# A change to a kernel

A Trainium2 kernel in raw Bass for eight cores. Each change is traced through the code before it is run; then its result is given, and at the end why.

## The inputs

From the reference program:

~~~python
kernel_name = 'mk_seq_preln_d1_jaxref_2048_c3ff24'
def setup_inputs(seed: int = 0):
    np.random.seed(seed)
    _w = jnp.asarray
    def _L0_attn_setup():
        import jax, jax.numpy as jnp
        import numpy as np
        EPS = 1e-06
        N_HEADS = 16
        D_NOPE = 128
        D_ROPE = 64
        def rmsnorm(x, g):
            xf = x.astype(jnp.float32)
            n = xf * jax.lax.rsqrt(jnp.mean(xf * xf, axis=-1, keepdims=True) + EPS)
            return n.astype(x.dtype) * g
        def rope(x):
            S, D = (x.shape[-2], x.shape[-1])
            freqs = 1.0 / 10000.0 ** (jnp.arange(0, D, 2, dtype=jnp.float32) / D)
            ang = jnp.arange(S, dtype=jnp.float32)[:, None] * freqs
            ang = jnp.repeat(ang, 2, axis=-1)
            cos, sin = (jnp.cos(ang), jnp.sin(ang))
            x2 = x.reshape(*x.shape[:-1], D // 2, 2)
            xr = jnp.stack([-x2[..., 1], x2[..., 0]], axis=-1).reshape(x.shape)
            return x * cos + xr * sin
        key = jax.random.key(seed)
        ks = jax.random.split(key, 9)
        def w(k, shape):
            return jax.random.normal(k, shape, dtype=jnp.float32) * shape[0] ** (-0.5)
        return {'x': jax.random.normal(ks[0], (2, 2048, 2048), dtype=jnp.float32), 'w_dq': w(ks[1], (2048, 512)), 'g_q': jnp.ones((512,), dtype=jnp.float32), 'w_uq': w(ks[2], (512, 3072)), 'w_dkv': w(ks[3], (2048, 512)), 'g_kv': jnp.ones((512,), dtype=jnp.float32), 'w_ukrope': w(ks[4], (2048, 64)), 'w_uv': w(ks[5], (512, 2048)), 'w_uknope': w(ks[6], (512, 2048)), 'w_o': w(ks[7], (2048, 2048))}
    _L0_attn_in = _L0_attn_setup()
    def _L0_ffn_setup():
        import jax, jax.numpy as jnp
        import numpy as np
        EPS = 1e-08
        def _quantize(w):
            gamma = jnp.mean(jnp.abs(w))
            return jnp.clip(jnp.round(w / (gamma + EPS)), -1.0, 1.0)
        def _bitlinear(x, w):
            return jnp.matmul(x, _quantize(w).T)
        key = jax.random.key(seed)
        k1, k2, k3, k4 = jax.random.split(key, 4)
        d, h = (2048, 5632)
        x = jax.random.normal(k1, (4, 2048, d), dtype=jnp.float32)
        w1 = jax.random.normal(k2, (h, d), dtype=jnp.float32)
        w2 = jax.random.normal(k3, (h, d), dtype=jnp.float32)
        w3 = jax.random.normal(k4, (d, h), dtype=jnp.float32)
        return {'x': x, 'w1': w1, 'w2': w2, 'w3': w3}
    _L0_ffn_in = _L0_ffn_setup()
    _d = {
        "L0_attn_x": _L0_attn_in["x"],
        "L0_attn_w_dq": _L0_attn_in["w_dq"],
        "L0_attn_g_q": _L0_attn_in["g_q"],
        "L0_attn_w_uq": _L0_attn_in["w_uq"],
        "L0_attn_w_dkv": _L0_attn_in["w_dkv"],
        "L0_attn_g_kv": _L0_attn_in["g_kv"],
        "L0_attn_w_ukrope": _L0_attn_in["w_ukrope"],
        "L0_attn_w_uv": _L0_attn_in["w_uv"],
        "L0_attn_w_uknope": _L0_attn_in["w_uknope"],
        "L0_attn_w_o": _L0_attn_in["w_o"],
        "L0_ffn_w1": _L0_ffn_in["w1"],
        "L0_ffn_w2": _L0_ffn_in["w2"],
        "L0_ffn_w3": _L0_ffn_in["w3"],
    }
    _x0 = _d["L0_attn_x"]
    _d["L0_attn_x"] = jax.random.normal(jax.random.fold_in(jax.random.key(seed), 1), (8, 2048, 2048), dtype=_x0.dtype)
    del _x0
    return _d
~~~

## The kernel

This version passes the check below. Parts that the changes do not touch are left out, as marked.

~~~python
from contextlib import ExitStack
import numpy as np
import ml_dtypes
import concourse.bass as bass
import concourse.mybir as mybir
from concourse.bass_utils import run_bass_kernel_spmd
F32 = mybir.dt.float32
BF16 = mybir.dt.bfloat16
AF = mybir.ActivationFunctionType
OP = mybir.AluOpType
AX = mybir.AxisListType
S, D, H, DN, DR, DQ, DKV, HD = 2048, 2048, 16, 128, 64, 512, 512, 5632
NT, KC, HC = S // 128, D // 128, HD // 128
NEG_MASK = -30000.0
QSCALE = float(1.0 / np.sqrt(np.float64(192.0)))
N_CORES = 8
NS = 8 * H
PW = 17 * 128
VW = 130
LW = 1088
TILES = [t for i in range(8) for t in (i, 15 - i)]
CHUNKS = [(m, r, h) for m in range(3) for r in range(HC) for h in range(2)]
ABS_LAT = 2
ABS_OUT = 4
_CACHE = {}
def _chunk_schedule():
    c = 0
    lat, att, out = {}, {}, {}
    for t in range(NT):
        lat[t] = list(range(c, c + ABS_LAT))
        c += ABS_LAT
    for s in range(NS):
        h, i = divmod(s, 8)
        if h < 15 and i in (1, 2, 3, 5, 6, 7):
            att[s] = [c]
            c += 1
    for n in range(14):
        out[n] = list(range(c, c + ABS_OUT))
        c += ABS_OUT
    return lat, att, out, c
LAT_ABS, ATT_ABS, OUT_ABS, N_EARLY = _chunk_schedule()
def _ffn_chunks():
    out, c = {}, N_EARLY
    for i in range(88):
        n = 2 if i % 5 == 4 else 1
        out[i] = [x for x in range(c, c + n) if x < len(CHUNKS)]
        c += n
    return out
FFN_ABS = _ffn_chunks()
def _b_slot(h, i):
    if h >= 15:
        return None
    if i in (0, 2):
        if h >= 12:
            return None
        return ("r", h // 4 + 1, 2 * (h % 4) + i // 2)
    j = {1: 0, 4: 1, 5: 2, 6: 3}.get(i)
    return None if j is None else ("v", h + 1, j)
def _a_slot(h, i):
    if h >= 15:
        return None
    return ("q" if i % 2 == 0 else "k", h + 1, i // 2)
def _slot_counts():
# ... lines 64 to 69 left out
    for s in range(NS):
        h, i = divmod(s, 8)
        if _a_slot(h, i):
            act[_a_slot(h, i)] = len(act) + 1
# ... lines 74 to 76 left out
SA, SD = _slot_counts()
def _rope_index(key):
    return 8 * key[1] + key[2]
def build():
    nc = bass.Bass("TRN2", target_bir_lowering=False,
                   dynamic_dma_scratch_size=8192)
    x_hbm = nc.dram_tensor("x", [S, D], F32, kind="ExternalInput")
    wlat_hbm = nc.dram_tensor("w_lat", [128, KC * LW], F32,
                              kind="ExternalInput")
    gq_hbm = nc.dram_tensor("g_q", [128, DQ], F32, kind="ExternalInput")
    gkv_hbm = nc.dram_tensor("g_kv", [128, DKV], F32, kind="ExternalInput")
    wh_hbm = nc.dram_tensor("w_head", [H, 128, 4 * 384], F32,
                            kind="ExternalInput")
    wr_hbm = nc.dram_tensor("w_rope", [4, 128, 4 * 256], F32,
                            kind="ExternalInput")
    wo_hbm = nc.dram_tensor("w_o", [D, D], F32, kind="ExternalInput")
    w_hbm = [nc.dram_tensor(n, [HD, D], F32, kind="ExternalInput")
             for n in ("w1_p", "w2_p", "w3_p")]
    idn_hbm = nc.dram_tensor("idn", [128, 128], BF16, kind="ExternalInput")
    mask_hbm = nc.dram_tensor("maskd", [128, 128], BF16, kind="ExternalInput")
    qc_hbm = nc.dram_tensor("q_c", [128, S], F32, kind="ExternalInput")
    qs_hbm = nc.dram_tensor("q_s", [128, S], F32, kind="ExternalInput")
    kc_hbm = nc.dram_tensor("k_c", [128, NT * 32], F32, kind="ExternalInput")
    ks_hbm = nc.dram_tensor("k_s", [128, NT * 32], F32, kind="ExternalInput")
    y_hbm = nc.dram_tensor("y", [S, D], F32, kind="ExternalOutput")
    xnew_hbm = nc.dram_tensor("x_new", [S, D], F32, kind="Internal")
    gsum_hbm = nc.dram_tensor("gsum", [128], F32, kind="Internal")
    wt_hbm = [nc.dram_tensor(n, [HC, 128, D], BF16, kind="Internal")
              for n in ("w1qT", "w2qT", "w3qT")]
    def sem(name):
        return nc.alloc_semaphore(name=name)
    place = [nc.sbuf_base + (-nc.sbuf_base) % 32]
    def sb(name, cols, dt, at=None):
        size = cols * (4 if dt == F32 else 2)
        if at is None:
            at = place[0]
            place[0] = at + size + (-size) % 32
        t = nc.alloc_sbuf_tensor_at(name, [128, cols], dt, offset=at)
        return t, at
# ... lines 116 to 122 left out
    idn_sb, _ = sb("idn_sb", 128, BF16)
# ... lines 124 to 127 left out
    L, _ = sb("L", 9 * 2048, BF16)
    cos_sb, cos_at = sb("cos_sb", 2048, F32)
    sin_sb, sin_at = sb("sin_sb", 2048, F32)
# ... lines 131 to 155 left out
    P = [P0, P1, P2]
    PT = [sb(f"PT{i}", PW, BF16)[0] for i in range(3)]
    assert place[0] <= nc.sbuf_usable_end, place[0]
    wlat, _ = sb("wlat", KC * LW, BF16, at=bb_at)
    at = bb_at + KC * LW * 2
    xT = [sb(f"xT{i}", 2048, BF16, at=at + 4096 * i)[0] for i in range(3)]
    at += 3 * 4096
    lt = [sb(f"lt{i}", 2048, BF16, at=at + 4096 * i)[0] for i in range(2)]
    at += 2 * 4096
    tok = [sb(f"tok{i}", 1152, BF16, at=at + 2304 * i)[0] for i in range(3)]
    assert at + 3 * 2304 <= bb_at + NT * 4096
    xs = [sb(f"xs{i}", 2048, F32, at=p_at + 8192 * i)[0] for i in range(3)]
    ktc, _ = sb("ktc", 512, F32, at=hd_at[2])
# ... lines 169 to 172 left out
    wo_at = ([cos_at, cos_at + 4096, sin_at, sin_at + 4096]
             + eo_at[0:2]
             + [L_at for L_at in range(main_at, main_at + 8 * 4096, 4096)]
             + eo_at[2:4])
    wo = [sb(f"wo{k}", 2048, BF16, at=wo_at[k])[0] for k in range(KC)]
    xo = [sb(f"xo{i}", 2048, F32, at=hd_at[i])[0] for i in range(4)]
    ot = [sb(f"ot{i}", 2048, BF16, at=wh_at + 4096 * i)[0] for i in range(3)]
    lo = [sb("lo0", 2048, BF16, at=p2_at)[0], sb("lo1", 2048, BF16, at=p_at)[0]]
    ps = nc.alloc_psum_tensor("ps", [128, 4096], F32)
    PP, PO = 6 * 512, 7 * 512
    s_c, s_i = sem("const"), sem("init")
    with nc.Block("init") as blk:
        @blk.sync
        def _(e):
            e.dma_start(idn_sb[:, :], idn_hbm.ap()).then_inc(s_c, 16)
            e.dma_start(mask_sb[:, :], mask_hbm.ap()).then_inc(s_c, 16)
            e.dma_start(ktc[:, :], kc_hbm.ap()).then_inc(s_c, 16)
            e.dma_start(kts[:, :], ks_hbm.ap()).then_inc(s_c, 16)
            e.dma_start(gq_sb[:, :], gq_hbm.ap()).then_inc(s_c, 16)
            e.dma_start(gkv_sb[:, :], gkv_hbm.ap()).then_inc(s_c, 16)
            e.wait_ge(s_c, 96)
        @blk.vector
        def _(e):
            e.memset(onesr[:, :], 1.0)
            e.memset(cst[:, 0:1], 1e-5)
            e.memset(cst[:, 1:2], 1e-6)
            for i in range(2):
                e.memset(vv[i][:, :], 1.0)
    s_x = [sem(f"x{i}") for i in range(3)]
    s_xT = [sem(f"xT{i}") for i in range(3)]
    s_L = [sem(f"L{i}") for i in range(4)]
    s_wl = [sem(f"wl{i}") for i in range(4)]
    s_wh = [sem(f"wh{i}") for i in range(2)]
    s_wr = [sem(f"wr{i}") for i in range(2)]
    s_cs = sem("cossin")
    s_bn, s_sd, s_nm = sem("bn"), sem("sd"), sem("nm")
    s_lat, s_rs, s_tok = sem("lat"), sem("rs"), sem("tok")
    s_g = [sem(f"g{i}") for i in range(2)]
    s_ga = sem("ga")
    s_sa, s_sd2 = sem("slot_act"), sem("slot_dve")
    s_ea, s_ed, s_rp = sem("evac_act"), sem("evac_dve"), sem("rope")
    s_qr = sem("qr")
    s_sA, s_sB, s_sC = sem("scA"), sem("scB"), sem("scC")
    s_mn, s_mC = sem("maxAB"), sem("maxC")
    s_eA, s_eB, s_eC = sem("expA"), sem("expB"), sem("expC")
    s_pt = [sem(f"pt{i}") for i in range(3)]
    s_pv, s_oe = sem("pv"), sem("oe")
    s_wo = sem("wo")
# ... lines 221 to 226 left out
    def chunk_src(c):
        m, r, hf = CHUNKS[c]
        return w_hbm[m].ap()[r * 128:(r + 1) * 128,
                             hf * 1024:(hf + 1) * 1024]
    with nc.Block("main") as blk:
        @blk.sync
        def _(e):
            def xload(t):
                if t >= 3:
                    e.wait_ge(s_nm, t - 2)
                e.dma_start(xs[t % 3][:, :],
                            x_hbm.ap()[t * 128:(t + 1) * 128, :]
                            ).then_inc(s_x[t % 3], 16)
            def gload(c):
                if c >= 2:
                    e.wait_ge(s_ga, c - 1)
                e.dma_start(gb[c % 2][:, :], chunk_src(c)
                            ).then_inc(s_g[c % 2], 16)
            def ltrans(t):
                e.wait_ge(s_tok, t + 1)
                if t >= 4:
                    e.wait_ge(s_L[t % 4], 16 * (t // 4))
                e.dma_start_transpose(
                    L[:, :].rearrange("p (a b) -> p a b", b=2048)
                    [:, :, t * 128:(t + 1) * 128],
                    tok[t % 3][:, :]).then_inc(s_L[t % 4], 16)
            for t in range(3):
                xload(t)
            e.dma_start(cos_sb[:, :], qc_hbm.ap()).then_inc(s_cs, 16)
            e.dma_start(sin_sb[:, :], qs_hbm.ap()).then_inc(s_cs, 16)
            for c in LAT_ABS[0]:
                gload(c)
            for t in range(NT):
                e.wait_ge(s_nm, t + 1)
                if t >= 3:
                    e.wait_ge(s_lat, t - 2)
                e.dma_start_transpose(
                    xT[t % 3][:, :].rearrange("p (a b) -> p a b", b=128),
                    lt[t % 2][:, :]).then_inc(s_xT[t % 3], 16)
                if t + 3 < NT:
                    xload(t + 3)
                if t >= 2:
                    ltrans(t - 2)
                if t + 1 < NT:
                    for c in LAT_ABS[t + 1]:
                        gload(c)
            ltrans(NT - 2)
            ltrans(NT - 1)
            for c in ATT_ABS.get(0, []) + ATT_ABS.get(1, []):
                gload(c)
            def otrans(n):
                t = TILES[n]
                e.wait_ge(s_oe, 121 + n // 2)
                if n >= 3:
                    e.wait_ge(s_wp, 4 * (n - 2))
                e.dma_start_transpose(
                    ot[n % 3][:, :].rearrange("p (a b) -> p a b", b=128),
                    BB[:, t * 2048:(t + 1) * 2048]
                ).then_inc(s_ot[n % 3], 16)
            def xoload(n):
                t = TILES[n]
                if n >= 4:
                    e.wait_ge(s_xw[n % 4], 16 * (n // 4))
                e.dma_start(xo[n % 4][:, :],
                            x_hbm.ap()[t * 128:(t + 1) * 128, :]
                            ).then_inc(s_xo[n % 4], 16)
            for s in range(NS):
# ... lines 294 to 299 left out
                for c in ATT_ABS.get(s + 2, []):
                    gload(c)
                if s == 122:
                    e.wait_ge(s_sC, 120)
# ... lines 304 to 306 left out
                if s == 123:
                    e.wait_ge(s_sa, SA[("k", 15, 3)])
                    e.wait_ge(s_sd2, SD[("v", 15, 3)])
                if s >= 123 and s <= 125:
                    otrans(s - 123)
            xoload(2)
            e.wait_ge(s_pv, 128)
            xoload(3)
            for c in OUT_ABS[0][0:2]:
                gload(c)
            out_c = [c for n in range(14) for c in OUT_ABS[n]][2:]
            for n in range(NT):
                if n + 3 < NT:
                    otrans(n + 3)
                for c in out_c[4 * n:4 * n + 4]:
                    gload(c)
                t = TILES[n]
                e.wait_ge(s_ad, 4 * (n + 1))
                e.dma_start(xnew_hbm.ap()[t * 128:(t + 1) * 128, :],
                            xo[n % 4][:, :]).then_inc(s_xw[n % 4], 16)
                if n >= 1 and n + 3 < NT:
                    xoload(n + 3)
                e.wait_ge(s_on, n + 1)
                e.dma_start_transpose(
                    BB[:, t * 2048:(t + 1) * 2048]
                    .rearrange("p (a b) -> p a b", b=128),
                    lo[n % 2][:, :]).then_inc(s_bb[n % 2], 16)
            for i in range(4):
                e.wait_ge(s_xw[i], 64)
            for i in range(2):
                e.wait_ge(s_bb[i], 128)
        @blk.gpsimd
        def _(e):
            for q in range(4):
                e.dma_start(wlat[:, q * 4 * LW:(q + 1) * 4 * LW],
                            wlat_hbm.ap()[:, q * 4 * LW:(q + 1) * 4 * LW]
                            ).then_inc(s_wl[q], 16)
            def wrload(g):
                e.dma_start(wr[g % 2][:, :], wr_hbm.ap()[g, :, :]
                            ).then_inc(s_wr[g % 2], 16)
            def whload(h):
                e.dma_start(wh[h % 2][:, :], wh_hbm.ap()[h, :, :]
                            ).then_inc(s_wh[h % 2], 16)
            wrload(0)
            whload(0)
            wrload(1)
            whload(1)
            def rope(key):
                g, m = key[1], key[2]
                c = slice(m * 256, (m + 1) * 256)
                ropes[0] += 1
                if ropes[1]:
                    e.wait_ge(s_qr, ropes[1])
                e.wait_ge(s_ed, SD[key])
                e.tensor_tensor(epr[g % 2][:, c], rt[0][:, 0:256],
                                rt[1][:, 256:512], op=OP.subtract)
                e.tensor_tensor(opr[g % 2][:, c], rt[0][:, 256:512],
                                rt[1][:, 0:256], op=OP.add
                                ).then_inc(s_rp, 1)
            ropes = [0, 0]
            def qassemble(h):
                g, hl = divmod(h, 4)
                r = slice(32 * hl, 32 * hl + 32)
                ropes[1] = 4 * h + 4
                e.wait_ge(s_rp, ropes[0])
                if h >= 2:
                    e.wait_ge(s_sC, 8 * (h - 1))
                for n, (d, src) in enumerate(((0, epr), (32, opr),
                                              (64, epr), (96, opr))):
                    e.wait_ge(s_qr, 4 * h + n)
                    e.tensor_copy(qr[h % 2][d:d + 32, :], src[g % 2][r, :]
                                  ).then_inc(s_qr, 1)
            def woload(k):
                e.dma_start(wo[k][:, :],
                            wo_hbm.ap()[k * 128:(k + 1) * 128, :]
                            ).then_inc(s_wo, 16)
            for m in range(8):
                rope(("r", 0, m))
            qassemble(0)
            for h in range(H):
                if h + 2 < H:
                    e.wait_ge(s_sa, SA[("k", h, 3)])
                    e.wait_ge(s_sd2, SD[("v", h, 3)])
                    whload(h + 2)
                if h in (0, 4):
                    e.wait_ge(s_sd2, SD[("r", h // 4, 7)])
                    wrload(h // 4 + 2)
                if h < 12:
# ... lines 395 to 402 left out
                elif h == 12:
                    e.wait_ge(s_ed, SD[("r", 3, 7)])
                    woload(0)
                    woload(1)
# ... lines 407 to 413 left out
                if h >= 12 and h + 1 < H:
                    qassemble(h + 1)
            e.wait_ge(s_sa, SA[("k", 15, 3)])
            e.wait_ge(s_sd2, SD[("v", 15, 3)])
            for k in range(6, 14):
                woload(k)
# ... lines 420 to 423 left out
        def _(e):
            bank_free = {}
            def slot(key, bank):
                kind = key[0]
                c0 = bank * 512
                if kind == "r":
                    g, m = key[1], key[2]
                    e.wait_ge(s_wr[g % 2], 16 * (g // 2 + 1))
                    for half in range(2):
                        for kc in range(4):
                            ins = e.matmul(
                                ps[:, c0 + half * 256:c0 + half * 256 + 256],
                                wr[g % 2][:, kc * 256 + half * 128:
                                          kc * 256 + half * 128 + 128],
                                L[:, kc * 2048 + m * 256:
                                  kc * 2048 + (m + 1) * 256],
                                start=(kc == 0), stop=(kc == 3))
                    ins.then_inc(s_sd2, 1)
                    return
                h, j = key[1], key[2]
                w = wh[h % 2]
                e.wait_ge(s_wh[h % 2], 16 * (h // 2 + 1))
                if kind == "v":
                    for tl in range(4):
                        for kc in range(4):
                            c = (4 + kc) * 2048 + (4 * j + tl) * 128
                            ins = e.matmul(
                                ps[:, c0 + tl * 128:c0 + (tl + 1) * 128],
                                L[:, c:c + 128],
                                w[:, kc * 384 + 256:kc * 384 + 384],
                                start=(kc == 0), stop=(kc == 3))
                    ins.then_inc(s_sd2, 1)
                    return
                lo_ = 0 if kind == "q" else 1
                for kc in range(4):
                    c = (4 * lo_ + kc) * 2048 + j * 512
                    ins = e.matmul(
                        ps[:, c0:c0 + 512],
                        w[:, kc * 384 + lo_ * 128:kc * 384 + lo_ * 128 + 128],
                        L[:, c:c + 512], start=(kc == 0), stop=(kc == 3))
                ins.then_inc(s_sa, 1)
            def group(j):
                for i in range(4):
                    e.wait_ge(s_L[i], 16 * (j + 1))
                keys = [("r", 0, 2 * j), ("r", 0, 2 * j + 1), ("q", 0, j),
                        ("k", 0, j), ("v", 0, j)]
                for n, key in enumerate(keys):
                    bank = 6 + (5 * j + n) % 2
                    prev = bank_free.get(bank)
                    if prev is not None:
                        if prev[0] in ("q", "k"):
                            e.wait_ge(s_ea, SA[prev])
                        else:
                            e.wait_ge(s_ed, SD[prev])
                    slot(key, bank)
                    bank_free[bank] = key
            for t in range(NT):
                b0 = 1536 * (t % 2)
                e.wait_ge(s_xT[t % 3], 16 * (t // 3 + 1))
                if t >= 2:
                    e.wait_ge(s_tok, t - 1)
                for kc in range(KC):
                    if t == 0 and kc % 4 == 0:
                        e.wait_ge(s_wl[kc // 4], 16)
                    x_ = xT[t % 3][:, kc * 128:(kc + 1) * 128]
                    st, sp = (kc == 0), (kc == KC - 1)
                    e.matmul(ps[:, b0:b0 + 512], x_,
                             wlat[:, kc * LW:kc * LW + 512],
                             start=st, stop=sp)
                    e.matmul(ps[:, b0 + 512:b0 + 1024], x_,
                             wlat[:, kc * LW + 512:kc * LW + 1024],
                             start=st, stop=sp)
                    ins = e.matmul(ps[:, b0 + 1024:b0 + 1088], x_,
                                   wlat[:, kc * LW + 1024:kc * LW + 1088],
                                   start=st, stop=sp)
                ins.then_inc(s_lat, 1)
                if t in (6, 10):
                    group((t - 6) // 4)
            group(2)
            group(3)
            def scores(h, qi, k0, k1, col, done):
                hp = h % 2
                q0 = qi * 128
                diag = (k1 == qi + 1)
                spans = [(c, min(512, k1 * 128 - c))
                         for c in range(k0 * 128, k1 * 128, 512)]
                for c, n in spans:
                    o = col + c - k0 * 128
                    e.matmul(ps[:, o:o + n], qn[hp][:, q0:q0 + 128],
                             kn[hp][:, c:c + n], start=True, stop=False)
                for x, (c, n) in enumerate(spans):
                    o = col + c - k0 * 128
                    r = 64 * (x % 2)
                    ins = e.matmul(
                        ps[:, o:o + n], qr[hp][r:r + 64, q0:q0 + 128],
                        L[r:r + 64, 8 * 2048 + c:8 * 2048 + c + n],
                        start=False, stop=not (diag and x == len(spans) - 1))
                if diag:
                    o = col + (qi - k0) * 128
                    ins = e.matmul(ps[:, o:o + 128], idn_sb[:, :],
                                   mask_sb[:, :], start=False, stop=True)
                ins.then_inc(done, 1)
            def pv_small(s):
                h, i = divmod(s, 8)
                e.wait_ge(s_pt[s % 3], 16 * (s // 3 + 1))
                e.wait_ge(s_oe, s)
                if i == 0:
                    e.wait_ge(s_ed, SD[("v", h, 3)])
                for kt in range(i + 1):
                    e.matmul(ps[:, PO:PO + 129],
                             PT[s % 3][:, kt * 128:(kt + 1) * 128],
                             vv[h % 2][:, kt * VW:kt * VW + 129],
                             start=(kt == 0), stop=(kt == i))
            def pv_big(s):
                h, i = divmod(s, 8)
                for kt in range(16 - i):
                    b = i + 1 + kt
                    ins = e.matmul(ps[:, PO + 256:PO + 385],
                                   PT[s % 3][:, b * 128:(b + 1) * 128],
                                   vv[h % 2][:, kt * VW:kt * VW + 129],
                                   start=(kt == 0), stop=(kt == 15 - i))
                ins.then_inc(s_pv, 1)
            for s in range(NS):
                h, i = divmod(s, 8)
                if s == 0:
                    e.wait_ge(s_tok, NT)
                if i == 0:
                    e.wait_ge(s_ea, SA[("k", h, 3)])
                    e.wait_ge(s_qr, 4 * (h + 1))
                if s > 0:
# ... lines 554 to 559 left out
                if i == 0 and h > 0:
                    e.wait_ge(s_ed, SD[("v", h, 3)])
                scores(h, 15 - i, 8, 16 - i, 1024, s_sB)
                if s > 0:
                    e.wait_ge(s_eC, s)
                if i == 4 and _b_slot(h, 2):
                    e.wait_ge(s_ed, SD[_b_slot(h, 2)])
                elif i == 4 and _b_slot(h, 1):
                    e.wait_ge(s_ed, SD[_b_slot(h, 1)])
                scores(h, i, 0, i + 1, 2048, s_sC)
                if _a_slot(h, i):
                    e.wait_ge(s_ea, SA[_a_slot(h, i)] - 1)
                    slot(_a_slot(h, i), 6)
                if s >= 2:
                    pv_big(s - 2)
                if _b_slot(h, i):
                    e.wait_ge(s_ed, SD[_b_slot(h, i)] - 1)
                    slot(_b_slot(h, i), 5 if i < 4 else 3)
            for n in range(NT):
                o0 = 2048 * (n % 2)
                e.wait_ge(s_ot[n % 3], 16 * (n // 3 + 1))
                if n == 0:
                    e.wait_ge(s_eB, NS)
                    e.wait_ge(s_wo, 16 * KC)
                if n == 1:
                    e.wait_ge(s_eC, NS)
                    e.wait_ge(s_oe, NS)
                for q in range(4):
                    if n >= 2:
                        e.wait_ge(s_ad, 4 * (n - 2) + q + 1)
                    for kc in range(KC):
                        ins = e.matmul(
                            ps[:, o0 + q * 512:o0 + (q + 1) * 512],
                            ot[n % 3][:, kc * 128:(kc + 1) * 128],
                            wo[kc][:, q * 512:(q + 1) * 512],
                            start=(kc == 0), stop=(kc == KC - 1))
                    ins.then_inc(s_wp, 1)
                if n == 0:
                    for s in (NS - 2, NS - 1):
# ... lines 599 to 601 left out
        def _(e):
            def absum(c):
                e.wait_ge(s_g[c % 2], 16 * (c // 2 + 1))
                e.activation(gb[c % 2][:, :], gb[c % 2][:, :], AF.Abs,
                             accum_out=gpart[:, c:c + 1]).then_inc(s_ga, 1)
            def evac(key, bank):
                kind, h, j = key
                e.wait_ge(s_sa, SA[key])
                dst = (qn if kind == "q" else kn)[h % 2]
                e.activation(dst[:, j * 512:(j + 1) * 512],
                             ps[:, bank * 512:(bank + 1) * 512], AF.Copy,
                             scale=QSCALE if kind == "q" else 1.0
                             ).then_inc(s_ea, 1)
            def lnsqrt(t):
                e.wait_ge(s_bn, t + 1)
                c = 32 + 2 * (t % 2)
                e.activation(stat[:, 36 + t % 2:37 + t % 2],
                             stat[:, c + 1:c + 2], AF.Sqrt,
                             bias=cst[:, 0:1]).then_inc(s_sd, 1)
            def rms(t):
                b0 = 1536 * (t % 2)
                c = 40 + 2 * (t % 2)
                e.wait_ge(s_lat, t + 1)
                for k in range(2):
                    e.activation(sq[k][:, :],
                                 ps[:, b0 + 512 * k:b0 + 512 * k + 512],
                                 AF.Square, accum_out=stat[:, c + k:c + k + 1])
                e.drain()
                e.activation(stat[:, c + 4:c + 6], stat[:, c:c + 2], AF.Sqrt,
                             scale=1.0 / 512.0, bias=cst[:, 1:2]
                             ).then_inc(s_rs, 1)
            def qk_group(j):
                evac(("q", 0, j), 6 + (5 * j + 2) % 2)
                evac(("k", 0, j), 6 + (5 * j + 3) % 2)
            lnsqrt(0)
            for t in range(NT + 2):
                if t + 1 < NT:
                    lnsqrt(t + 1)
                if t >= 2:
                    rms(t - 2)
                if t in (8, 12):
                    qk_group((t - 8) // 4)
                for c in LAT_ABS.get(t, []):
                    absum(c)
            qk_group(2)
            qk_group(3)
            for s in range(NS):
                h, i = divmod(s, 8)
                if _a_slot(h, i):
                    evac(_a_slot(h, i), 6)
                off = (i + 1) * 128
                nb = (8 - i) * 128
                p = P[s % 3]
                bias = stat[:, 4 + s % 2:5 + s % 2]
                e.wait_ge(s_mn, s + 1)
                if s >= 3:
                    e.wait_ge(s_pt[s % 3], 16 * (s // 3))
                e.activation(p[:, off:off + 1024], ps[:, 0:1024], AF.Exp,
                             bias=bias).then_inc(s_eA, 1)
                e.activation(p[:, off + 1024:off + 1024 + nb],
                             ps[:, 1024:1024 + nb], AF.Exp,
# ... lines 663 to 667 left out
                for c in ATT_ABS.get(s, []):
                    absum(c)
            for n in range(NT):
                e.wait_ge(s_ob, n + 1)
                c = 60 + 2 * (n % 2)
# ... lines 673 to 678 left out
        def _(e):
            def stats(t):
                e.wait_ge(s_x[t % 3], 16 * (t // 3 + 1))
                for k in range(4):
                    b = 160 + 24 * (t % 2) + 6 * k
                    e.bn_stats(stat[:, b:b + 6],
                               xs[t % 3][:, k * 512:(k + 1) * 512])
                e.drain()
                c = 32 + 2 * (t % 2)
                b = 160 + 24 * (t % 2)
                e.bn_aggr(stat[:, c:c + 2], stat[:, b:b + 24]
                          ).then_inc(s_bn, 1)
            def norm(t):
                c = 32 + 2 * (t % 2)
                e.wait_ge(s_sd, t + 1)
                rc = stat[:, 38 + t % 2:39 + t % 2]
                e.reciprocal(rc, stat[:, 36 + t % 2:37 + t % 2])
                if t >= 2:
                    e.wait_ge(s_xT[(t - 2) % 3], 16 * ((t - 2) // 3 + 1))
                e.drain()
                e.tensor_scalar(lt[t % 2][:, :], xs[t % 3][:, :],
                                stat[:, c:c + 1], rc,
                                op0=OP.subtract, op1=OP.mult
                                ).then_inc(s_nm, 1)
            def post(t):
                b0 = 1536 * (t % 2)
                c = 44 + 2 * (t % 2)
                k = tok[t % 3]
                e.wait_ge(s_rs, t + 1)
                r = 48 + 2 * (t % 2)
                e.reciprocal(stat[:, r:r + 2], stat[:, c:c + 2])
                if t >= 3:
                    e.wait_ge(s_L[(t - 3) % 4], 16 * ((t - 3) // 4 + 1))
                kr = ps[:, b0 + 1024:b0 + 1088].rearrange(
                    "p (a b) -> p a b", b=32)
                cb = ktc[:, t * 32:(t + 1) * 32].unsqueeze(1).to_broadcast(
                    [128, 2, 32])
                sb_ = kts[:, t * 32:(t + 1) * 32].unsqueeze(1).to_broadcast(
                    [128, 2, 32])
                k0 = 128 * (t % 2)
                t0 = krt[:, k0:k0 + 64].rearrange("p (a b) -> p a b", b=32)
                t1 = krt[:, k0 + 64:k0 + 128].rearrange("p (a b) -> p a b", b=32)
                e.tensor_tensor(t0, kr, cb, op=OP.mult)
                e.tensor_tensor(t1, kr, sb_, op=OP.mult)
                e.drain()
                for kind in range(2):
                    g = (gq_sb, gkv_sb)[kind]
                    e.scalar_tensor_tensor(
                        k[:, kind * 512:(kind + 1) * 512],
                        ps[:, b0 + kind * 512:b0 + (kind + 1) * 512],
                        stat[:, r + kind:r + kind + 1], g[:, :],
                        op0=OP.mult, op1=OP.mult)
                kd = k[:, 1024:1152].rearrange("p (a b) -> p a b", b=64)
                e.tensor_tensor(
                    kd[:, :, 0:32],
                    krt[:, k0:k0 + 32].unsqueeze(1).to_broadcast([128, 2, 32]),
                    krt[:, k0 + 96:k0 + 128].unsqueeze(1).to_broadcast([128, 2, 32]),
                    op=OP.subtract)
                e.tensor_tensor(
                    kd[:, :, 32:64],
                    krt[:, k0 + 32:k0 + 64].unsqueeze(1)
                    .to_broadcast([128, 2, 32]),
                    krt[:, k0 + 64:k0 + 96].unsqueeze(1).to_broadcast([128, 2, 32]),
                    op=OP.add).then_inc(s_tok, 1)
            def evac(key, bank):
                b = ps[:, bank * 512:(bank + 1) * 512]
                e.wait_ge(s_sd2, SD[key])
                if key[0] == "v":
                    h, j = key[1], key[2]
                    e.tensor_copy(
                        vv[h % 2][:, :].rearrange("p (a b) -> p a b", b=VW)
                        [:, 4 * j:4 * j + 4, 0:128],
                        b.rearrange("p (a b) -> p a b", b=128)
                    ).then_inc(s_ed, 1)
                    return
                m, n = key[2], _rope_index(key)
                if n == 0:
                    e.wait_ge(s_cs, 32)
                if n >= 1:
                    e.wait_ge(s_rp, n)
                b2 = b.rearrange("p (a b) -> p a b", b=256)
                for t_, tab in ((rt[0], cos_sb), (rt[1], sin_sb)):
                    ins = e.tensor_tensor(
                        t_[:, :].rearrange("p (a b) -> p a b", b=256), b2,
                        tab[:, m * 256:(m + 1) * 256].unsqueeze(1)
                        .to_broadcast([128, 2, 256]), op=OP.mult)
                ins.then_inc(s_ed, 1)
            def rv_group(j):
                evac(("r", 0, 2 * j), 6 + (5 * j) % 2)
                evac(("r", 0, 2 * j + 1), 6 + (5 * j + 1) % 2)
                evac(("v", 0, j), 6 + (5 * j + 4) % 2)
            stats(0)
            for t in range(NT + 2):
                if t + 1 < NT:
                    stats(t + 1)
                if t < NT:
                    norm(t)
                if t >= 2:
                    post(t - 2)
                if t in (8, 12):
                    rv_group((t - 8) // 4)
            rv_group(2)
            rv_group(3)
            def oevac(s):
                h, i = divmod(s, 8)
                e.wait_ge(s_pv, s + 1)
                o2 = ps[:, PO:PO + 512].rearrange("p (a b) -> p a b", b=256)
                rl = stat[:, 54 + 2 * (s % 2):56 + 2 * (s % 2)].unsqueeze(2)
                e.reciprocal(rl, o2[:, :, 128:129])
                e.drain()
                dst = BB[:, :].rearrange("p (a b) -> p a b", b=2048)
                step = 15 - 2 * i
                e.tensor_tensor(
                    dst[:, i:16 - i:step, h * 128:(h + 1) * 128],
                    o2[:, :, 0:128],
                    rl.to_broadcast([128, 2, 128]),
                    op=OP.mult).then_inc(s_oe, 1)
            for s in range(NS):
                h, i = divmod(s, 8)
                nb = (8 - i) * 128
                e.wait_ge(s_sA, s + 1)
# ... lines 800 to 812 left out
                if s >= 1:
                    hb, ib = divmod(s - 1, 8)
                    if _b_slot(hb, ib):
                        evac(_b_slot(hb, ib), 5 if ib < 4 else 3)
                if s >= 2:
                    oevac(s - 2)
            def outadd(n):
                e.wait_ge(s_xo[n % 4], 16 * (n // 4 + 1))
                o0 = 2048 * (n % 2)
                for q in range(4):
                    c = slice(q * 512, (q + 1) * 512)
                    e.wait_ge(s_wp, 4 * n + q + 1)
                    e.tensor_tensor(xo[n % 4][:, c],
                                    ps[:, o0 + q * 512:o0 + (q + 1) * 512],
                                    xo[n % 4][:, c], op=OP.add
                                    ).then_inc(s_ad, 1)
# ... lines 829 to 862 left out
        def _(e):
            for m in range(2):
                e.reduce_sum(stat[:, m:m + 1], gpart[:, 88 * m:88 * m + 88],
                             axis=AX.X)
            e.drain().then_inc(s_g1, 1)
            e.wait_ge(s_g2, 1)
            for sg in range(2):
                f = 1.0 if sg == 0 else -1.0
                e.tensor_scalar(tcol[:, 3 * sg:3 * sg + 2], ps[:, 0:2],
                                f * 0.5 / (HD * D), f * 5e-9,
                                op0=OP.mult, op1=OP.add)
        @blk.tensor
        def _(e):
            e.wait_ge(s_g1, 1)
            e.matmul(ps[:, 0:2], onesr[:, :], stat[:, 0:2], start=True,
                     stop=True).then_inc(s_g2, 1)
# ... lines 879 to 881 left out
FT, NP = 1024, 2
NSTG, NWQ = 3, 4
NI = 132
def _emit_ffn(nc, BB, ffn_at, gpart, gb, tcol, stat, ps, w_hbm, wt_hbm,
              xnew_hbm, y_hbm, gsum_hbm, chunk_src):
    def sem(name):
        return nc.alloc_semaphore(name="f_" + name)
# ... lines 889 to 895 left out
    def src_of(i):
        return (i % 2, i // 2) if i < 88 else (2, i - 88)
# ... lines 898 to 903 left out
    def sb(name, cols, dt):
        size = cols * (4 if dt == F32 else 2)
        t = nc.alloc_sbuf_tensor_at(name, [128, cols], dt, offset=place[0])
        place[0] += size
        return t
    with ExitStack() as ctx:
# ... lines 910 to 917 left out
        BT = BB[:, :].rearrange("p (t c) -> p t c", c=2048)
        sg = [dump[:, 0:1024], dump[:, 1024:2048]]
        def px(m, c):
            return pf[2 * (c % 2) + m]
        def pu(tl):
            return pf[tl // 2][:, (tl % 2) * 512:(tl % 2) * 512 + 512]
        def xslot(R, tl):
            c = ((R % 2) * 8 + tl) * 1024
            return BB[:, c:c + 1024].bitcast(F32)
        with nc.Block("ffn") as blk:
            @blk.sync
            def _(e):
                def spill(i):
                    m, b = src_of(i)
                    e.wait_ge(s_wq, i + 1)
                    e.dma_start(wt_hbm[m].ap()[b, :, :],
                                wq[i % NWQ][:, :]).then_inc(s_sp[i % NWQ], 16)
# ... lines 935 to 959 left out
            def _(e):
                def xload(R):
                    p, r = divmod(R, 4)
                    if R == 0:
                        e.wait_ge(s_pe, 88)
                    if R >= 2:
                        e.wait_ge(s_y[R % 2], 128 * (R // 2))
                    for tl in range(8):
                        t0 = p * FT + tl * 128
                        e.dma_start(
                            xslot(R, tl),
                            xnew_hbm.ap()[t0:t0 + 128, r * 512:(r + 1) * 512]
                        ).then_inc(s_xn[R % 2], 16)
                e.wait_ge(s_gs, 1)
                e.dma_start(gsum_hbm.ap(), stat[:, 2:3]).then_inc(s_gd[0], 16)
                e.wait_ge(s_gd[0], 16)
                e.dma_start(trep[:, :], gsum_hbm.ap().partition_broadcast(128)
# ... lines 977 to 992 left out
                def sigmoid(C):
                    e.wait_ge(s_pe, (C // HC) * NI + 2 * (C % HC) + 1)
                    if C >= 2:
                        e.wait_ge(s_h, C - 1)
                    e.activation(sg[C % 2], px(0, C)[:, :], AF.Sigmoid,
                                 scale=0.5).then_inc(s_sig, 1)
# ... lines 999 to 1017 left out
            def _(e):
                def hmul(C):
                    c = C % HC
                    e.wait_ge(s_sig, C + 1)
                    e.wait_ge(s_pe, (C // HC) * NI + 2 * c + 2)
                    e.tensor_tensor(h_sb[:, c * FT:(c + 1) * FT], sg[C % 2],
                                    px(1, C)[:, :], op=OP.mult
                                    ).then_inc(s_h, 1)
                def wadd(i):
                    e.wait_ge(s_sgn, i + 1)
                    e.tensor_tensor(wq[i % NWQ][:, :], wq[i % NWQ][:, :],
                                    Bs[:, :], op=OP.add).then_inc(s_wq, 1)
                def evac(R):
                    p, r = divmod(R, 4)
                    e.wait_ge(s_xn[R % 2], 128 * (R // 2 + 1))
                    for tl in range(8):
                        if tl < 7:
                            e.wait_ge(s_u, 7 * R + tl + 1)
                        else:
                            e.wait_ge(s_pe, NI * p + 88 + 11 * (r + 1))
                        e.scalar_tensor_tensor(
                            xslot(R, tl), pu(tl), 0.25, xslot(R, tl),
                            op0=OP.mult, op1=OP.add).then_inc(s_ov, 1)
                def absum(c):
                    e.wait_ge(s_g[(c - first) % 2],
                              16 * ((c - first) // 2 + 1))
                    e.tensor_reduce(gpart[:, c:c + 1], gb[c % 2][:, :],
                                    axis=AX.X, op=OP.add,
                                    apply_absolute_value=True
                                    ).then_inc(s_gv, 1)
                def third_threshold():
                    e.wait_ge(s_gd[1], 16)
                    e.reduce_sum(stat[:, 3:4], trep[:, :], axis=AX.X)
                    e.drain()
                    for sgn in range(2):
                        f = 1.0 if sgn == 0 else -1.0
                        ins = e.tensor_scalar(
                            tcol[:, 3 * sgn + 2:3 * sgn + 3], stat[:, 3:4],
                            f * 0.5 / (HD * D), f * 5e-9,
                            op0=OP.mult, op1=OP.add)
                    ins.then_inc(s_t3, 1)
                for i in range(NI):
                    wadd(i)
# ... lines 1061 to 1078 left out
            def _(e):
                def ready(p, i):
                    if p == 0:
                        e.wait_ge(s_wq, i + 1)
                    else:
                        e.wait_ge(s_l2[i % NWQ], 16 * (i // NWQ + 1))
                for p in range(NP):
                    for i in range(88):
                        c, m = divmod(i, 2)
                        C = p * HC + c
# ... lines 1089 to 1096 left out
                        for kc in range(KC):
                            for hf in range(2):
                                t0 = p * FT + hf * 512
                                ins = e.matmul(
# ... lines 1101 to 1105 left out
                                    start=(kc == 0), stop=(kc == KC - 1))
                        ins.then_inc(s_pe, 1)
                    for i in range(88, NI):
                        r, q = divmod(i - 88, 11)
                        R = 4 * p + r
# ... lines 1111 to 1114 left out
                        for tl in range(8):
# ... lines 1116 to 1127 left out
                            if q == 10 and tl < 7:
                                ins.then_inc(s_u, 1)
                        ins.then_inc(s_pe, 1)
def _prep_consts():
    i32 = np.arange(32)
# ... lines 1133 to 1135 left out
    for nm, v in (("c", np.cos(ang)), ("s", np.sin(ang))):
        out["q_" + nm] = np.ascontiguousarray(
            np.tile((v * QSCALE).astype(np.float32), (4, 1)))
# ... lines 1139 to 1145 left out
def _by_partition(w, cols):
    return w.reshape(-1, 128, cols).transpose(1, 0, 2).reshape(128, -1)
def _head_blocks(wuq, wukn, wuv):
    out = []
    for h in range(H):
        w = np.concatenate([wuq[:, 192 * h:192 * h + 128],
                            wukn[:, 128 * h:128 * h + 128],
                            wuv[:, 128 * h:128 * h + 128]], axis=1)
        out.append(_by_partition(w, 384))
    return np.ascontiguousarray(np.stack(out))
def _rope_blocks(wuq):
    out = []
    for g in range(4):
        cols = [192 * (4 * g + hl) + 128 + 2 * i + eo
                for eo in range(2) for hl in range(4) for i in range(32)]
        out.append(_by_partition(wuq[:, cols], 256))
    return np.ascontiguousarray(np.stack(out))
def _up_blocks(w):
    w = np.asarray(w, np.float32).reshape(HC, 128, KC, 128)
    return np.ascontiguousarray(w.transpose(0, 3, 2, 1)).reshape(HD, D)
def _down_blocks(w):
    w = np.asarray(w, np.float32).reshape(4, 512, 11, 4, 128)
    return np.ascontiguousarray(w.transpose(0, 2, 4, 3, 1)).reshape(HD, D)
# ... lines 1169 to 1206 left out
~~~

## The check

Each version is built for the chip and then run in the instruction-level simulator with its race detector on. The run must end, and the outputs must be finite and agree with the reference within bounds. A version can fail by a data race, a semaphore race, a deadlock, NaN or inf, wrong values, a read of memory that it has not written, or a refusal by the build. The simulator fills memory that was never written with NaN and refuses most reads of bytes that still belong to an earlier tile.

## Change 1, to the kernel above

~~~diff
--- before.py
+++ after.py
@@ -20,18 +20,13 @@
 LW = 1088
 TILES = [t for i in range(8) for t in (i, 15 - i)]
 CHUNKS = [(m, r, h) for m in range(3) for r in range(HC) for h in range(2)]
-ABS_LAT = 2
 ABS_OUT = 4
 _CACHE = {}
 def _chunk_schedule():
     c = 0
     lat, att, out = {}, {}, {}
-    for t in range(NT):
-        lat[t] = list(range(c, c + ABS_LAT))
-        c += ABS_LAT
     for s in range(NS):
-        h, i = divmod(s, 8)
-        if h < 15 and i in (1, 2, 3, 5, 6, 7):
+        if s < 120:
             att[s] = [c]
             c += 1
     for n in range(14):
@@ -199,7 +194,7 @@
             for i in range(2):
                 e.memset(vv[i][:, :], 1.0)
     s_x = [sem(f"x{i}") for i in range(3)]
-    s_xT = [sem(f"xT{i}") for i in range(3)]
+    s_xp, s_xa, s_xv = sem("xp"), sem("xT_act"), sem("xT_dve")
     s_L = [sem(f"L{i}") for i in range(4)]
     s_wl = [sem(f"wl{i}") for i in range(4)]
     s_wh = [sem(f"wh{i}") for i in range(2)]
@@ -252,24 +247,14 @@
                     tok[t % 3][:, :]).then_inc(s_L[t % 4], 16)
             for t in range(3):
                 xload(t)
-            e.dma_start(cos_sb[:, :], qc_hbm.ap()).then_inc(s_cs, 16)
-            e.dma_start(sin_sb[:, :], qs_hbm.ap()).then_inc(s_cs, 16)
-            for c in LAT_ABS[0]:
-                gload(c)
             for t in range(NT):
-                e.wait_ge(s_nm, t + 1)
-                if t >= 3:
-                    e.wait_ge(s_lat, t - 2)
-                e.dma_start_transpose(
-                    xT[t % 3][:, :].rearrange("p (a b) -> p a b", b=128),
-                    lt[t % 2][:, :]).then_inc(s_xT[t % 3], 16)
                 if t + 3 < NT:
                     xload(t + 3)
+                if t == 2:
+                    e.dma_start(cos_sb[:, :], qc_hbm.ap()).then_inc(s_cs, 16)
+                    e.dma_start(sin_sb[:, :], qs_hbm.ap()).then_inc(s_cs, 16)
                 if t >= 2:
                     ltrans(t - 2)
-                if t + 1 < NT:
-                    for c in LAT_ABS[t + 1]:
-                        gload(c)
             ltrans(NT - 2)
             ltrans(NT - 1)
             for c in ATT_ABS.get(0, []) + ATT_ABS.get(1, []):
@@ -347,6 +332,7 @@
             def whload(h):
                 e.dma_start(wh[h % 2][:, :], wh_hbm.ap()[h, :, :]
                             ).then_inc(s_wh[h % 2], 16)
+            e.wait_ge(s_lat, 1)
             wrload(0)
             whload(0)
             wrload(1)
@@ -477,14 +463,27 @@
                             e.wait_ge(s_ed, SD[prev])
                     slot(key, bank)
                     bank_free[bank] = key
-            for t in range(NT):
+            def xtrans(t):
+                e.wait_ge(s_nm, t + 1)
+                for hf in range(2):
+                    prev = bank_free.pop(6 + hf, None)
+                    if prev is not None and prev[0] in ("q", "k"):
+                        e.wait_ge(s_ea, SA[prev])
+                    elif prev is not None:
+                        e.wait_ge(s_ed, SD[prev])
+                    elif t >= 1:
+                        e.wait_ge((s_xa, s_xv)[hf], t)
+                    pb = ps[:, PP + 512 * hf:PP + 512 * hf + 512].bitcast(BF16)
+                    for k in range(8):
+                        kc = 8 * hf + k
+                        ins = e.transpose(
+                            pb[:, k * 128:(k + 1) * 128],
+                            lt[t % 2][:, kc * 128:(kc + 1) * 128],
+                            idn_sb[:, :])
+                    ins.then_inc(s_xp, 1)
+            def latents(t, k0, k1):
                 b0 = 1536 * (t % 2)
-                e.wait_ge(s_xT[t % 3], 16 * (t // 3 + 1))
-                if t >= 2:
-                    e.wait_ge(s_tok, t - 1)
-                for kc in range(KC):
-                    if t == 0 and kc % 4 == 0:
-                        e.wait_ge(s_wl[kc // 4], 16)
+                for kc in range(k0, k1):
                     x_ = xT[t % 3][:, kc * 128:(kc + 1) * 128]
                     st, sp = (kc == 0), (kc == KC - 1)
                     e.matmul(ps[:, b0:b0 + 512], x_,
@@ -496,8 +495,27 @@
                     ins = e.matmul(ps[:, b0 + 1024:b0 + 1088], x_,
                                    wlat[:, kc * LW + 1024:kc * LW + 1088],
                                    start=st, stop=sp)
-                ins.then_inc(s_lat, 1)
+                if k1 == KC:
+                    ins.then_inc(s_lat, 1)
+            xtrans(0)
+            xtrans(1)
+            e.wait_ge(s_xa, 2)
+            e.wait_ge(s_xv, 2)
+            for q in range(4):
+                e.wait_ge(s_wl[q], 16)
+                for t in range(2):
+                    latents(t, 4 * q, 4 * q + 4)
+            xtrans(2)
+            for t in range(2, NT):
+                if t + 1 < NT:
+                    xtrans(t + 1)
+                e.wait_ge(s_xa, t + 1)
+                e.wait_ge(s_xv, t + 1)
+                e.wait_ge(s_tok, t - 1)
+                latents(t, 0, KC)
                 if t in (6, 10):
+                    for hf in range(2):
+                        e.wait_ge((s_xa, s_xv)[hf], t + 2)
                     group((t - 6) // 4)
             group(2)
             group(3)
@@ -633,6 +651,13 @@
             def qk_group(j):
                 evac(("q", 0, j), 6 + (5 * j + 2) % 2)
                 evac(("k", 0, j), 6 + (5 * j + 3) % 2)
+            def xevac(t):
+                e.wait_ge(s_xp, 2 * t + 1)
+                if t >= 3:
+                    e.wait_ge(s_lat, t - 2)
+                e.activation(xT[t % 3][:, 0:1024],
+                             ps[:, PP:PP + 512].bitcast(BF16), AF.Copy
+                             ).then_inc(s_xa, 1)
             lnsqrt(0)
             for t in range(NT + 2):
                 if t + 1 < NT:
@@ -641,6 +666,8 @@
                     rms(t - 2)
                 if t in (8, 12):
                     qk_group((t - 8) // 4)
+                if t < NT:
+                    xevac(t)
                 for c in LAT_ABS.get(t, []):
                     absum(c)
             qk_group(2)
@@ -694,7 +721,7 @@
                 rc = stat[:, 38 + t % 2:39 + t % 2]
                 e.reciprocal(rc, stat[:, 36 + t % 2:37 + t % 2])
                 if t >= 2:
-                    e.wait_ge(s_xT[(t - 2) % 3], 16 * ((t - 2) // 3 + 1))
+                    e.wait_ge(s_xp, 2 * (t - 1))
                 e.drain()
                 e.tensor_scalar(lt[t % 2][:, :], xs[t % 3][:, :],
                                 stat[:, c:c + 1], rc,
@@ -767,6 +794,13 @@
                 evac(("r", 0, 2 * j), 6 + (5 * j) % 2)
                 evac(("r", 0, 2 * j + 1), 6 + (5 * j + 1) % 2)
                 evac(("v", 0, j), 6 + (5 * j + 4) % 2)
+            def xevac(t):
+                e.wait_ge(s_xp, 2 * t + 2)
+                if t >= 3:
+                    e.wait_ge(s_lat, t - 2)
+                e.tensor_copy(xT[t % 3][:, 1024:2048],
+                              ps[:, PO:PO + 512].bitcast(BF16)
+                              ).then_inc(s_xv, 1)
             stats(0)
             for t in range(NT + 2):
                 if t + 1 < NT:
@@ -777,6 +811,8 @@
                     post(t - 2)
                 if t in (8, 12):
                     rv_group((t - 8) // 4)
+                if t < NT:
+                    xevac(t)
             rv_group(2)
             rv_group(3)
             def oevac(s):
~~~

### Trace

**Step 1. Hunks in order.**
- Schedule: `ABS_LAT` and the `lat` chunks go. `att[s] = [c]` for every s < 120, so the chunk numbering moves (`gb`, `gpart`, `s_g`, `s_ga`).
- Semaphores: `s_xT[3]` becomes `s_xp`, `s_xa`, `s_xv`.
- Sync: the DMA transpose into `xT` and the latent-phase `gload`s go; the cos/sin loads move to t == 2.
- GpSimd: `e.wait_ge(s_lat, 1)` before the first `wrload`/`whload`.
- TensorE: `xtrans` transposes `lt` into banks 6 and 7; `latents` is split, with tiles 0 and 1 interleaved; an extra wait precedes `group`.
- ScalarE: `xevac`, bank 6 to `xT[:, 0:1024]`.
- VectorE: the `norm` wait changes; `xevac`, bank 7 to `xT[:, 1024:2048]`.

**Step 2. Chunk numbers.** Does every sum still reach `gpart`? Attention gives chunks 0..119, and 14 × 4 gives 120..175, so `N_EARLY` is 176. The threshold block reads columns 0:88 and 88:176, exactly the chunks summed by then. `_ffn_chunks` starts at 176 and has 88 + 17 = 105 places for 88 chunks; 264 is reached at i = 73 (74 + 14 = 88). Before, 178 left 86 chunks, ending at i = 71. The lines that request the third sum are left out, so whether they follow the chunk number cannot be read. `first` is set in left-out lines too; 176 and 178 are both even, so the printed parity `(c - first) % 2` still pairs with `c % 2`.

**Step 3. Does the attention chunk pipeline block?** Sync issues chunks 0 and 1 before the loop, then at s issues chunk s+2, which waits `s_ga` ≥ s+1. That is chunk s, summed by ScalarE in iteration s after the exps. ScalarE's chunk s was issued at sync s-2. At s = 0: chunk 2 waits for 1. At s = 60: chunk 62 waits for 61. At s = 117: chunk 119 waits for 118. ScalarE at s+1 needs `s_pt` from s-2, whose issue lies in left-out sync lines, but chunk s+2 comes later in that queue than iteration s-2. `OUT_ABS[0][0:2]` is 120 and 121; they need 119 and 120 sums, and chunk 119 is summed at s = 119. A buffer `gb[c%2]` is refilled only after the sum of c-2, so this ordering is complete.

**Step 4. Operands of the transpose.** `ps[:, PP+512*hf : +512].bitcast(BF16)` is 1024 bf16, eight 128-column outputs filling one 2 KiB bank. `lt` and `idn_sb` are bf16, matching the Trainium skill's PSUM page: a transpose writes the input dtype uncast, and with unit step and even 4-byte-aligned runs each element lands at its own address. That page also allows several transposes in one bank, as none accumulates. Reads of bf16 PSUM are legal for ScalarE and VectorE, and both write SBUF. Output column k is lt[token, kc*128+p], the layout `xT[p, kc, token]` that `latents` slices. `idn_sb` landed in the init block, whose sync waits for 96. The new layout therefore agrees with its reader.

**Step 5. First trips, for a cycle.** VectorE t = 0: stats(1), norm(0) gives `s_nm` 1, then xevac(0) waits `s_xp` 2. PE xtrans(0) needs only `s_nm` 1 and gives `s_xp` 1, 2. ScalarE xevac(0) needs 1. PE xtrans(1) waits `s_nm` 2 and `s_xa`, `s_xv` ≥ 1. Both copies of tile 1 follow, then PE passes `s_xa`, `s_xv` ≥ 2 and runs four quarters on tiles 0 (banks 0–2) and 1 (banks 3–5). `s_lat` becomes 1, then 2; neither needs a later copy. At t = 2 VectorE runs norm(2) before post(0), so `s_nm` 3 releases xtrans(2). ScalarE runs rms(0), with `s_lat` 1 already coming, then xevac(2). PE's xtrans(3) needs `s_nm` 4 and `s_xa`, `s_xv` ≥ 3: VectorE finishes post(0), xevac(2), then norm(3). No wait points at work behind itself.

**Step 6. Middle trip, t general.** xtrans(t) comes after latents(t-2) and before latents(t-1). post(t-2) and rms(t-2) need latents(t-2), already past; xevac(t) needs `s_lat` ≥ t-2, which is tile t-3. That is precisely the previous owner of `xT[t%3]`, so the overwrite is covered on both engines. `lt[t%2]`: norm(t) waits `s_xp` ≥ 2(t-1), both halves of tile t-2. PSUM `b0`: latents(t) waits `s_tok` ≥ t-1, so post(t-2) has read the same banks, and it follows `s_rs`, after the Square reads.

**Step 7. Do groups collide with transposes in banks 6 and 7?** At t = 6: xtrans(7), latents(6), then `s_xa`, `s_xv` ≥ 8, so tile 7 has left both banks. `bank_free` is empty. group(0) uses 6, 7, 6, 7, 6 for r, r, q, k, v. ScalarE and VectorE evacuate at iteration 8, before xevac(8); post(6) needs `s_lat` 7, given before the group. PE's q waits for r0, k for r1, v for q, and both engines reach these without tile 8's transposes. Next, xtrans(8) pops bank 6 = v, waiting `s_ed`, and bank 7 = k, waiting `s_ea`. Its `s_nm` 9 came from norm(8), before rv_group(0). xtrans(9) finds nothing and waits for `s_xa`, `s_xv` ≥ 9. At t = 10, group(1) starts at bank 7; k lands in 6 and v in 7, and xtrans(12) chooses by key kind. `_slot_counts` is partly left out; its keys are unchanged.

**Step 8. Last trip.** At t = 15 there is no xtrans, and `s_xa`, `s_xv` ≥ 16 precede latents(15). group(2) therefore finds banks 6 and 7 drained although `bank_free` holds nothing. group(3) uses the keys of group(2). `s_L` 64 needs ltrans(15), which needs post(15) at VectorE t = 17, and that needs latents(15) and ltrans(12).

**Step 9. Moved loads.** Sync's xload(t+3) waits `s_nm` t+1, protecting `xs`. cos/sin are issued at t = 2 before ltrans(0), and the first rope evacuation waits `s_cs` 32 at iteration 8. GpSimd waits `s_lat` 1 after issuing all `wlat` quarters, which PE needs; `wr`/`wh` are first needed by group(0), long afterwards. No printed use of `s_xT` remains.

**Step 10. Semaphore ownership.** `s_xp` is incremented by PE only, `s_xa` by ScalarE only, `s_xv` by VectorE only; each rise is attached to its producing instruction. The Trainium skill's TensorE page states that matmuls complete in program order, so the increment on the eighth transpose covers the first seven.

**Step 11. Weighing.** No printed path leads to a fault. The riskiest new access is the PE's reuse of banks 6 and 7 between transposes and `group` slots; `e.wait_ge((s_xa, s_xv)[hf], t + 2)` on entry and the popped-key waits on exit close it. The residual doubt is the left-out third-sum trigger. The forecast is a pass.

Verdict before the run: it passes the check (chance of passing: 86 in 100).

### Result

The version passed the check. It also gave the right result on a Trainium2 chip.

## Why change 1 passed

A near version deadlocked:

~~~text
DeadlockException: Deadlock detected!
simulate(): machine quiescent with 5 timeline(s) still parked — deadlock:
  Core 0: DVE waits for PE, PE waits for DVE.
  Core 0: DVE is stuck at I-12136 (EventSemaphore, just before kernel.py:801): xp (Sem105) is 16 and must be >= 18. PE I-2039 (Matmult, kernel.py:479) would add 1, but comes 39 instructions after I-2000, where PE is stuck; 15 more instructions would add to it.
  Core 0: PE is stuck at I-2000 (EventSemaphore, just before kernel.py:446): evac_dve (Sem133) is 0 and must be >= 1. DVE I-12164 (TensorTensor, kernel.py:788) would add 1, but comes 28 instructions after I-12136, where DVE is stuck; 95 more instructions would add to it.
[cut]
~~~

From that version to this one:

~~~diff
--- before.py
+++ after.py
@@ -665,6 +665,6 @@
                 if t >= 2:
                     rms(t - 2)
-                if t in (9, 13):
-                    qk_group((t - 9) // 4)
+                if t in (8, 12):
+                    qk_group((t - 8) // 4)
                 if t < NT:
                     xevac(t)
@@ -810,6 +810,6 @@
                 if t >= 2:
                     post(t - 2)
-                if t in (9, 13):
-                    rv_group((t - 9) // 4)
+                if t in (8, 12):
+                    rv_group((t - 8) // 4)
                 if t < NT:
                     xevac(t)
~~~

Most fragile is the meeting of `group(0)` with the next transposes. PE runs `group(0)` at t = 6, after `xtrans(7)`, and its banks run 6, 7, 6, 7, 6. The q slot reuses bank 6, so PE waits there for `s_ed` ≥ 1, DVE's evacuation of `("r", 0, 0)`. Only after the group does PE reach `xtrans(8)`, which raises `s_xp` to 17 and 18.

On DVE, `xevac(8)` waits `2 * t + 2` = 18. So `rv_group(0)` must stand before `xevac(8)` in DVE's in-order stream. `if t in (8, 12): rv_group((t - 8) // 4)`, ahead of the new `if t < NT: xevac(t)`, does that.

The near version ran the groups at t = 9 and 13. Its message shows the cycle: DVE is stuck with xp at 16, needing 18; PE is stuck with evac_dve at 0, needing 1. DVE's increment comes 28 instructions behind its own wait, and PE's first missing one 39 behind its wait. ScalarE has the same order: with t = 9, `qk_group(0)` would follow a wait for `s_xp` 17 (likely a second block; not named by the printed message).

The deciding rule comes from code and message: an engine stopped at a wait cannot reach an increment that stands later in its own stream. t = 12 protects `group(1)` likewise, ahead of `xevac(12)` (its t = 13 counterpart was not reached).

The trace in hindsight. Step 7 decided it: both engines evacuate "at iteration 8, before xevac(8)", without needing tile 8's transposes; the near run shows the cycle when that order is reversed. Step 11 named the PE's entry and exit waits as the closing lines; they guard bank reuse, while the placement ahead of `xevac(8)` prevents the deadlock. Recounted: `N_EARLY` = 176, FFN places 105, chunk 264 reached at i = 73, group banks 6, 7, 6, 7, 6 and 7, 6, 7, 6, 7. Steps 2, 3 and 7 leaned partly on left-out lines (`first`, the third-sum trigger, some sync lines, `_slot_counts`) and said so for most. The pass settles the open doubt about the third-sum trigger for this version.

To carry over. When a per-tile hand-off to PE is inserted into loops that also evacuate occasional PE groups, check on each evacuating engine that the group's evacuation precedes the first wait for a PE increment that PE issues after a wait for that evacuation.
